# Splitting the front projection into a q/k part and a v/u part with its own semaphore, and moving the v/u matmuls and the current-score reduction later in the attention pipeline step

A Trainium2 kernel in raw Bass, reviewed for correctness before it was run.

## The reference

~~~python
import numpy as np
import jax
import jax.numpy as jnp
def _softmax(x, axis=-1):
    return jax.nn.softmax(x, axis=axis)
def _gelu(x):
    return jax.nn.gelu(x, approximate=True)
def _silu(x):
    return jax.nn.silu(x)
def _sigmoid(x):
    return jax.nn.sigmoid(x)
def _layernorm(x, axis=-1, eps=1e-05):
    m = jnp.mean(x, axis=axis, keepdims=True)
    v = jnp.var(x, axis=axis, keepdims=True)
    return (x - m) / jnp.sqrt(v + eps)
def _scatter_add(tgt, idx, src, axis=0):
    return tgt.at[idx].add(src)
def _segment_sum(src, seg, n):
    return jax.ops.segment_sum(src, seg, n)
kernel_name = 'mk_sandwich_d1_jaxref_r4_3758f4'
def setup_inputs(seed: int=0):
    np.random.seed(seed)
    _w = jnp.asarray
    def _L0_attn_setup():
        import jax, jax.numpy as jnp
        import numpy as np
        H_HEADS = 16
        SEG = 64
        EPS = 1e-06
        key = jax.random.key(seed)
        ks = jax.random.split(key, 6)
        B, T, D = (2, 1024, 256)
        sc = 1.0 / np.sqrt(D)
        return {'x': jax.random.normal(ks[0], (B, T, D), jnp.float32), 'norm_w': jnp.ones((D,), jnp.float32), 'Wq': jax.random.normal(ks[1], (D, D), jnp.float32) * sc, 'Wk': jax.random.normal(ks[2], (D, D), jnp.float32) * sc, 'Wv': jax.random.normal(ks[3], (D, D), jnp.float32) * sc, 'Wo': jax.random.normal(ks[4], (D, D), jnp.float32) * sc, 'Wu': jax.random.normal(ks[5], (D, D), jnp.float32) * sc}
    _L0_attn_in = _L0_attn_setup()
    def _L0_ffn_setup():
        import jax, jax.numpy as jnp
        import numpy as np
        H = 256
        I = 256
        E = 16
        K = 4
        LIMIT = 7.0
        ALPHA = 1.702
        EPS = 1e-05
        key = jax.random.key(seed)
        ks = jax.random.split(key, 8)
        x = jax.random.normal(ks[0], (2, 128, H), dtype=jnp.float32)
        norm_scale = jnp.ones((H,), dtype=jnp.float32)
        wg = jax.random.normal(ks[1], (H, E), dtype=jnp.float32) * 0.02
        bg = jax.random.normal(ks[2], (E,), dtype=jnp.float32) * 0.02
        w1 = jax.random.normal(ks[3], (E, H, 2 * I), dtype=jnp.float32) * 0.02
        b1 = jax.random.normal(ks[4], (E, 2 * I), dtype=jnp.float32) * 0.02
        w2 = jax.random.normal(ks[5], (E, I, H), dtype=jnp.float32) * 0.02
        b2 = jax.random.normal(ks[6], (E, H), dtype=jnp.float32) * 0.02
        return {'x': x, 'norm_scale': norm_scale, 'wg': wg, 'bg': bg, 'w1': w1, 'b1': b1, 'w2': w2, 'b2': b2}
    _L0_ffn_in = _L0_ffn_setup()
    _d = {'L0_attn_x': _L0_attn_in['x'], 'L0_attn_norm_w': _L0_attn_in['norm_w'], 'L0_attn_Wq': _L0_attn_in['Wq'], 'L0_attn_Wk': _L0_attn_in['Wk'], 'L0_attn_Wv': _L0_attn_in['Wv'], 'L0_attn_Wo': _L0_attn_in['Wo'], 'L0_attn_Wu': _L0_attn_in['Wu'], 'L0_ffn_norm_scale': _L0_ffn_in['norm_scale'], 'L0_ffn_wg': _L0_ffn_in['wg'], 'L0_ffn_bg': _L0_ffn_in['bg'], 'L0_ffn_w1': _L0_ffn_in['w1'], 'L0_ffn_b1': _L0_ffn_in['b1'], 'L0_ffn_w2': _L0_ffn_in['w2'], 'L0_ffn_b2': _L0_ffn_in['b2']}
    _x0 = _d['L0_attn_x']
    _d['L0_attn_x'] = jax.random.normal(jax.random.fold_in(jax.random.key(seed), 1), (2, 2048, 256), dtype=_x0.dtype)
    del _x0
    return _d
def reference(L0_attn_x, L0_attn_norm_w, L0_attn_Wq, L0_attn_Wk, L0_attn_Wv, L0_attn_Wo, L0_attn_Wu, L0_ffn_norm_scale, L0_ffn_wg, L0_ffn_bg, L0_ffn_w1, L0_ffn_b1, L0_ffn_w2, L0_ffn_b2):
    def _L0_attn_ref(x, norm_w, Wq, Wk, Wv, Wo, Wu):
        import jax, jax.numpy as jnp
        import numpy as np
        H_HEADS = 16
        SEG = 64
        EPS = 1e-06
        B, T, D = x.shape
        H = H_HEADS
        dk = D // H
        N = T // SEG
        xn = x * jax.lax.rsqrt(jnp.mean(x * x, axis=-1, keepdims=True) + EPS) * norm_w
        def proj(W):
            return (xn @ W.T).reshape(B, T, H, dk)
        q, k, v = (proj(Wq), proj(Wk), proj(Wv))
        pq = jax.nn.elu(q) + 1.0
        pk = jax.nn.elu(k) + 1.0
        pqc = pq.reshape(B, N, SEG, H, dk)
        pkc = pk.reshape(B, N, SEG, H, dk)
        vc = v.reshape(B, N, SEG, H, dk)
        S_chunk = jnp.einsum('bnchk,bnchv->bnhkv', pkc, vc)
        S_cum = jnp.cumsum(S_chunk, axis=1)
        S_excl = S_cum - S_chunk
        boundary_states = S_cum
        inter = jnp.einsum('bnchk,bnhkv->bnchv', pqc, S_excl)
        tri = jnp.tril(jnp.ones((SEG, SEG), x.dtype))
        A = jnp.einsum('bnchk,bndhk->bnhcd', pqc, pkc) * tri
        intra = jnp.einsum('bnhcd,bndhv->bnchv', A, vc)
        zk = pkc.sum(axis=2)
        z_excl = jnp.cumsum(zk, axis=1) - zk
        z = z_excl[:, :, None] + jnp.cumsum(pkc, axis=2)
        denom = jnp.einsum('bnchk,bnchk->bnch', pqc, z) + EPS
        attn_out = ((inter + intra) / denom[..., None]).reshape(B, T, D) @ Wo.T
        x_out = x + attn_out
        xc = x.reshape(B, N, SEG, D)
        m_stack = xc.mean(axis=2)
        counts = jnp.arange(1, SEG + 1, dtype=x.dtype)[None, None, :, None]
        m_current = (jnp.cumsum(xc, axis=2) / counts).reshape(B, T, D)
        causal_mask = (jnp.arange(T) // SEG)[:, None] > jnp.arange(N)[None, :]
        u = x @ Wu.T
        scale = 1.0 / jnp.sqrt(jnp.asarray(D, x.dtype))
        sc_cached = jnp.einsum('btd,bnd->btn', u, m_stack) * scale
        sc_cached = jnp.where(causal_mask[None], sc_cached, -jnp.inf)
        sc_cur = jnp.sum(u * m_current, axis=-1, keepdims=True) * scale
        attn_w = jax.nn.softmax(jnp.concatenate([sc_cached, sc_cur], axis=-1), axis=-1)
        gates_cached = attn_w[..., :N]
        gate_current = attn_w[..., N:]
        h_retrieved = jnp.einsum('btn,bthk,bnhkv->bthv', gates_cached, pq, boundary_states).reshape(B, T, D)
        retrieval_scale = 1.0
        return gate_current * x_out + retrieval_scale * h_retrieved
    def _L0_ffn_ref(x, norm_scale, wg, bg, w1, b1, w2, b2):
        import jax, jax.numpy as jnp
        import numpy as np
        H = 256
        I = 256
        E = 16
        K = 4
        LIMIT = 7.0
        ALPHA = 1.702
        EPS = 1e-05
        shape = x.shape
        xf = x.reshape(-1, shape[-1])
        xn = xf * jax.lax.rsqrt(jnp.mean(xf * xf, axis=-1, keepdims=True) + EPS) * norm_scale
        logits = xn @ wg + bg
        vals, idx = jax.lax.top_k(logits, K)
        gates = jax.nn.softmax(vals, axis=-1)
        gate_full = jnp.einsum('tke,tk->te', jax.nn.one_hot(idx, E, dtype=gates.dtype), gates)
        h = jnp.einsum('th,ehd->etd', xn, w1) + b1[:, None, :]
        a = jnp.minimum(h[..., ::2], LIMIT)
        b = jnp.clip(h[..., 1::2], -LIMIT, LIMIT)
        s = a * jax.nn.sigmoid(ALPHA * a) * (b + 1.0)
        y = jnp.einsum('eti,eih->eth', s, w2) + b2[:, None, :]
        t = jnp.einsum('eth,te->th', y, gate_full)
        return x + t.reshape(shape)
    x = L0_attn_x
    x = x + _layernorm(_L0_attn_ref(_layernorm(x, axis=-1), L0_attn_norm_w, L0_attn_Wq, L0_attn_Wk, L0_attn_Wv, L0_attn_Wo, L0_attn_Wu), axis=-1)
    x = x + _layernorm(_L0_ffn_ref(_layernorm(x, axis=-1), L0_ffn_norm_scale, L0_ffn_wg, L0_ffn_bg, L0_ffn_w1, L0_ffn_b1, L0_ffn_w2, L0_ffn_b2), axis=-1)
    return x
_drawn_inputs = setup_inputs
def setup_inputs(seed=0):
    import zlib
    import numpy as np
    out = dict(_drawn_inputs(seed))
    spreads = {'L0_attn_norm_w': (1.0, 0.2), 'L0_ffn_norm_scale': (1.0, 0.6)}
    factors = {'L0_attn_Wu': 4.224,
     'L0_ffn_wg': 4.835,
     'L0_ffn_bg': 8.0,
     'L0_ffn_w1': 4.676,
     'L0_ffn_b1': 8.0,
     'L0_ffn_w2': 4.537,
     'L0_ffn_b2': 26.988}
    for name, (base, spread) in spreads.items():
        noise = np.random.default_rng([zlib.crc32(name.encode()), seed]).standard_normal(out[name].shape)
        drawn = base * np.exp(spread * noise) if base else spread * noise
        out[name] = jnp.asarray(drawn.astype(out[name].dtype))
    for name, factor in factors.items():
        out[name] = (out[name] * factor).astype(out[name].dtype)
    return out
~~~

## The kernel before

This version passed the check below.

Parts that the change does not touch are left out, as marked.

~~~python
from contextlib import ExitStack
import numpy as np
import concourse.bass as bass
from concourse import mybir
P = 128
F32 = mybir.dt.float32
I32 = mybir.dt.int32
U32 = mybir.dt.uint32
F32R = mybir.dt.float32r
BF16 = mybir.dt.bfloat16
ALU = mybir.AluOpType
ACT = mybir.ActivationFunctionType
AX_X = mybir.AxisListType.X
ds = bass.ds
B, T, D = 2, 2048, 256
H, DK, SEG = 16, 16, 64
NT = T // P
NTT = B * NT
NSEG = T // SEG
DC = D // P
G = 4
HV = DK + 1
HG = H // 2
SW = 2 * HG * HV
RING = 8
E, TOPK, INNER = 16, 4, 256
CAP = B * T + P
WRING = 3
EW = 3 * 2 * 2 * INNER
WPIECES = 6
AREN = 15360
PASS = WRING * EW + 8 * D
NBLK = B * T * TOPK // P + E
IDCOL = D + E
ROW = 276
QT4 = 4
NQ = NT // QT4
SEGT = 4
TURNS = [-(-(2 * i + 1) // SEGT) for i in range(NT)]
NTURN = sum(TURNS)
PER_BATCH = 308
CREDIT = 2
LN_EPS, ATT_RMS_EPS, DEN_EPS, FFN_RMS_EPS = 1e-5, 1e-6, 1e-6, 1e-5
LIMIT, ALPHA = 7.0, 1.702
C_IDENT = 0
C_CAUSAL = C_IDENT + P
C_MEANS = C_CAUSAL + SEG
C_SEGMEAN = C_MEANS + P
C_HEADS = C_SEGMEAN + 2
C_SCORE = C_HEADS + HG * HV
C_BEFORE = C_SCORE + NT * (NSEG + 1)
C_IOTA = C_BEFORE + P
C_BASE = C_IOTA + E
C_TOK = C_BASE + E
C_BLK = C_TOK + NTT
C_SLOT = C_BLK + 2
C_ALL = C_SLOT + E
def constants():
# ... lines 59 to 65 left out
    c[:, C_HEADS:C_HEADS + HG * HV] = (p[:, None] // DK) == (np.arange(HG * HV)[None] // HV)
    score = np.zeros((P, NT, NSEG + 1), np.float32)
    for i in range(NT):
        seg = 2 * i + p // SEG
        score[:, i, :NSEG] = np.where(seg[:, None] > np.arange(NSEG)[None], 0.0, -1e30)
    c[:, C_SCORE:C_BEFORE] = score.reshape(P, -1)
    c[:, C_BEFORE:C_BEFORE + P] = p[:, None] < p[None]
# ... lines 73 to 81 left out
def program(nc, x_in, norm_w, Wq, Wk, Wv, Wo, Wu, norm_scale, wg, bg, w1, b1, w2, b2,
            const_in, fill_in, out, lists, sums, parts_dram, split_dram):
    with ExitStack() as ctx:
        def sb(name, shape, dt=F32):
            return ctx.enter_context(nc.sbuf_tensor(name, shape, dt))
        def sem(name):
            return ctx.enter_context(nc.semaphore(name))
        PS = ctx.enter_context(nc.psum_tensor("PS", [P, 8, 512], F32))
# ... lines 90 to 93 left out
        XO = sb("XO", [P, NT, D])
        arena = sb("arena", [P, AREN])
        with nc.sbuf_tensor("passes", [P, PASS], F32) as passes:
            pass
        products = sb("products", [P, PASS], F32R)
        PQT = arena[:, 0:4096].rearrange("p (i c t) -> p i c t", i=NT, c=2)
        SB = arena[:, 4096:4096 + NSEG * SW].rearrange("p (n c w) -> p n c w", n=NSEG, c=2)
        FS = arena[:, 0:NTT * D].rearrange("p (t d) -> p t d", t=NTT)
        spare = {"arena": 4096 + NSEG * SW, "passes": 0}
        def early(shape, where="passes"):
            n = int(np.prod(shape))
# ... lines 105 to 110 left out
        SC = early([NT, NSEG + 1], "arena")
        WT = early([DC, 4 * D])
# ... lines 113 to 122 left out
        MV = sb("MV", [P, NTT, 2])
        RS = sb("RS", [P, NTT])
        RR = sb("RR", [P, NTT])
        tmpS = sb("tmpS", [P, NTT])
        sqS = sb("sqS", [P, NTT])
        XS = early([2, D])
        MT = early([DC, NSEG])
        VM = early([DC, NSEG])
        XT = early([2, DC, P])
        MC = early([2, D])
        EX = sb("EX", [P, 2, 2 * D])
        RL = sb("RL", [P, 2, 2 * D])
        PF = sb("PF", [P, 2, 2, H, 32])
        V1 = sb("V1", [P, 2, H, HV])
        QT = sb("QT", [P, 2, G, P])
        F2 = early([2, 2, D])
        Q2 = early([2, 2, P])
        KT = early([2, G, P])
        AM = early([2, G * G, SEG]).rearrange("p b (j g) c -> p b j g c", j=G)
        SX = early([4, 2, HG * HV])
        AN = sb("AN", [P, 2, D])
        rden = sb("rden", [P, 2, H])
        ANT = early([2, DC, P])
        SCS = early([2, NSEG + 1])
# ... lines 147 to 150 left out
        NM = sb("NM", [P, NTT])
        LG = sb("LG", [P, QT4, E])
        M8 = sb("M8", [P, QT4, 8])
        I8 = sb("I8", [P, QT4, 8], U32)
        TV = sb("TV", [P, QT4, TOPK])
        TI = sb("TI", [P, QT4, TOPK])
        HN = EX[:].rearrange("p b (k d) -> p (b k) d", d=D)
        XNT = QT[:].rearrange("p b g t -> p (b g t)").rearrange("p (i c t) -> p i c t", i=QT4, c=DC)
        RLf = RL[:].rearrange("p b w -> p (b w)")
        OH = RLf[:, 0:QT4 * TOPK * E].rearrange("p (i j e) -> p i j e", j=TOPK, e=E)
        OT = RLf[:, 256:256 + QT4 * TOPK * E].rearrange("p (i j e) -> p i j e", j=TOPK, e=E)
        ST = RLf[:, 512:512 + 6 * NTT].rearrange("p (t s) -> p t s", t=NTT)
        MK = sb("MK", [P, QT4, E])
# ... lines 164 to 166 left out
        PR = sb("PR", [P, QT4, E])
        CNT = sb("CNT", [P, E])
        POSF = sb("POSF", [P, QT4, TOPK])
        POS = sb("POS", [P, NT, TOPK], I32)
        TOKI = sb("TOKI", [P, NTT], I32)
        RW = sb("RW", [P, NT, ROW])
        XR = RW[:, 0:RING]
# ... lines 174 to 177 left out
        cmp = sb("cmp", [P, 2, E])
        cmq = sb("cmq", [P, 2, E])
        blkE, blkC, blkR = sb("blkE", [P, 2]), sb("blkC", [P, 2]), sb("blkR", [P, 2])
        tabE = sb("tabE", [1, NBLK], I32)
        tabR = sb("tabR", [1, NBLK], I32)
        tabW = arena[0:1, NTT * D:NTT * D + NBLK].bitcast(I32)
        AHEAD = RING - 2
        tabA = arena[0:1, NTT * D + NBLK + E:NTT * D + 2 * NBLK + E].bitcast(I32)
        tabD = arena[0:1, NTT * D + NBLK:NTT * D + NBLK + E].bitcast(I32)
        blkW = sb("blkW", [P, 2])
        padF = sb("padF", [1, E])
        padR = sb("padR", [1, E], I32)
        b1s = arena[0:E, 6144:6144 + 2 * INNER]
        b2s = arena[0:E, 7168:7168 + D]
        bh = arena[0:E, 2048:2048 + 1152].bitcast(BF16).rearrange("e (k n) -> e k n", k=3)
        bres = arena[0:E, 4096:4096 + 1536].rearrange("e (k n) -> e k n", k=2)
        b1h = XO[0:3].rearrange("k i d -> k (i d)").bitcast(BF16).rearrange("k (e n) -> k e n", e=E)
        b2h = PF[0:3].rearrange("k a b h w -> k (a b h w)").bitcast(BF16).rearrange("k (e n) -> k e n", e=E)
        operands = products[:, WRING * EW:PASS]
        XRT = operands[:, 0:4 * D].rearrange("p (b h c t) -> p b h c t", b=2, h=2, c=DC)
        sTh, sTl = (operands[:, k * D:(k + 2) * D].rearrange("p (b c t) -> p b c t", b=2, c=DC)
                    for k in (4, 6))
        FO = products[:, 0:NTT * D].bitcast(F32).rearrange("p (t d) -> p t d", t=NTT)
        hA, hS = EX[:, :, 0:INNER], EX[:, :, INNER:2 * INNER]
        hB, sS = RL[:, :, 0:INNER], RL[:, :, INNER:2 * INNER]
        YS = AN
        (const_in_s, weights_in, x_in_s, bias_in, small_in) = map(
            sem, ("const_loaded", "weights_loaded", "x_loaded", "bias_loaded", "small_loaded"))
        wt_ready, wt_copied = sem("wt_ready"), sem("wt_copied")
        prep, sqrt_asked, sqrt_done = sem("prep_done"), sem("sqrt_asked"), sem("sqrt_done")
        dve = sem("dve_order")
        names = ("xs0_ready", "mean_ready", "mean_copied", "vm_ready", "vm_copied",
                 "xs_ready", "front_T_ready", "xT_copied", "mcur_copied", "proj_ready", "exp_done",
                 "relu_done", "v_copied", "score_taken", "feat_ready", "qkT_ready", "qT_copied",
                 "kT_copied", "q_stored", "state0_ready", "state0_kept", "scores_ready", "masked",
                 "raw_score_ready", "raw_score_read", "state1_ready", "state1_kept", "states_stored", "attn_ready", "attn_normed",
                 "attnT_ready", "attnT_copied", "wo_ready", "xo_done", "score_stored",
                 "gate_arg", "gate_exp", "gates_ready", "z_ready", "z_used", "combined",
                 "xn_ready", "xnT_ready", "xnT_copied", "sum_asked", "sum_normed", "q2_kept", "roots_ready", "rows_sent", "logit_ready", "logit_used",
                 "h_ready", "top_arg", "top_exp", "mask_ready", "rank_ready", "routed")
        S = {n: sem(n) for n in names}
        h_out = sem("h_stored")
        sc_out = sem("scattered")
        pad_out, table_ready = sem("fill_stored"), sem("table_ready")
        blocks_ready, blocks_T_ready = sem("blocks_ready"), sem("blocks_T_ready")
        w_in = sem("expert_weights")
        raw_in, split_made, split_out = sem("raw_piece_loaded"), sem("piece_split"), sem("piece_stored")
        biasq = sem("bias_parts")
        biasd = sem("bias_moved")
        xr_in = [sem(f"rows_loaded_{k}") for k in range(RING)]
        enames = ("xrT_ready", "xrT_copied", "hid_ready", "lin_ready", "sig_ready", "gate_lin_ready",
                  "s_ready", "sT_ready", "sT_copied", "xrT_low", "sT_low", "y_ready", "y_scaled", "sum_added", "result_ready")
        S.update({n: sem(n) for n in enames})
        added = [sem("even_block_added"), sem("odd_block_added")]
        sums_joined = sem("sums_joined")
        f_in = [sem(f"sums_loaded_{k}") for k in range(4)]
        fout = sem("out_stored")
        seeded = sem("seeded")
        ordD, ordB = sem("order_den"), sem("order_batch")
        ord3, ord4, ord5 = sem("order_stats"), sem("order_sum"), sem("order_top")
        ordE, final_asked, final_normed = sem("order_expert"), sem("final_roots"), sem("final_normed")
        turns = sem("waits_met")
        def met(eng):
            eng.sem_inc(turns, 1)
        def done(eng, name, count):
# ... lines 243 to 325 left out
            sp.wait_ge(split_out, 16 * 3 * E + 16)
            for e in range(WRING):
                load_weights(e)
            with sp.Fori((B - 1) * NQ, B * NQ - 1) as n:
                store_normed(n)
            store_normed(B * NQ - 1)
            done(sp, "xnT_copied", B * NT // 2)
            sp.dma_start(b1h, parts_dram[:, :, 0:2 * INNER]).then_inc(biasd, 16)
            sp.dma_start(b2h, parts_dram[:, :, 2 * INNER:3 * INNER]).then_inc(biasd, 16)
            sp.wait_ge(table_ready, 1)
            sp.wait_ge(small_in, 64)
            sp.dma_start(lists[E * CAP:E * CAP + P, :], fill[:].bitcast(F32)).then_inc(pad_out, 16)
            store_fill(sp, 0, E // 2)
            sp.wait_ge(pad_out, 16 * (E + 5))
            sp.wait_ge(sc_out, 16 * TOPK * NTT)
            for k in range(RING):
                load_rows(sp, k, k)
            for e in range(WRING, E):
                blocks = sp.value_load(tabD[0:1, e - WRING:e - WRING + 1], min_val=0, max_val=NBLK)
                sp.wait_ge(S["y_ready"], blocks + CREDIT)
                load_weights(e)
            done(sp, "sum_added", NBLK)
            for k in range(4):
                for dst, src in zip((FS, FO), sums_v):
                    sp.dma_start(dst[:, 8 * k:8 * k + 8, :], src[:, 8 * k:8 * k + 8, :]).then_inc(f_in[k], 16)
            for m in range(NTT // 4):
                done(sp, "result_ready", 4 * m + 4)
                sp.dma_start(out_v[4 * m * P:4 * (m + 1) * P, :].rearrange("(t p) d -> p t d", p=P),
                             FS[:, 4 * m:4 * m + 4]).then_inc(fout, 16)
            sp.wait_ge(fout, 16 * (NTT // 4))
        @block.tensor
        def _(pe):
            for n in ("mean_ready", "vm_ready", "front_T_ready", "proj_ready", "qkT_ready", "state0_ready",
                      "state1_ready", "raw_score_ready", "scores_ready", "attn_ready", "attnT_ready", "wo_ready", "z_ready",
                      "xnT_ready", "logit_ready", "rank_ready", "xrT_ready", "hid_ready", "sT_ready", "y_ready"):
                pe.sem_inc(S[n], CREDIT)
            pe.sem_inc(seeded, 1)
            pe.wait_ge(seeded, 5)
            pe.wait_ge(const_in_s, 16)
            pe.wait_ge(weights_in, 96)
            for k in range(5):
                for oc in range(DC):
                    for c in range(DC):
                        w = Wun[:, oc, c * P:(c + 1) * P] if k == 4 else wraw[:, k, oc, c * P:(c + 1) * P]
                        last = pe.transpose(PS[:, k, c * D + oc * P:c * D + (oc + 1) * P], w, ident)
                last.then_inc(wt_ready, 1)
            pe.wait_ge(wt_copied, 5 * DC)
            def pass0(b):
                for i in range(NT):
                    done(pe, "xs0_ready", b * NT + i + 1)
                    for c in range(DC):
                        last = pe.matmul(PS[:, c, 2 * i:2 * i + 2], lhsT=XO[:, i, c * P:(c + 1) * P],
                                         rhs=const[:, C_SEGMEAN:C_SEGMEAN + 2], start=True, stop=True)
                inc(last, "mean_ready")
                done(pe, "mean_copied", b + 1)
                for c in range(DC):
                    for oc in range(DC):
                        last = pe.matmul(PS[:, 2, c * NSEG:(c + 1) * NSEG], lhsT=Wun[:, oc, c * P:(c + 1) * P],
                                         rhs=MT[:, oc, :], start=(oc == 0), stop=(oc == DC - 1))
                inc(last, "vm_ready")
                done(pe, "vm_copied", b + 1)
                pe.matmul(PS[:, 7, 0:SW], lhsT=zeros[:, 0:P], rhs=zeros[:], start=True, stop=False,
                          skip_group_check=True)
            def front_T(b, s, p):
                done(pe, "xs_ready", b * NT + s + 1)
                done(pe, "masked", b * NT + s - 1)
                for c in range(DC):
                    pe.transpose(PS[:, 2, c * P:(c + 1) * P], XS[:, p, c * P:(c + 1) * P], ident)
                inc(pe.matmul(PS[:, 2, D:2 * D], lhsT=const[:, C_MEANS:C_MEANS + P], rhs=XS[:, p],
                              start=True, stop=True), "front_T_ready")
            def project(b, s, p):
                t = b * NT + s
                done(pe, "xT_copied", t + 1)
                done(pe, "exp_done", t)
                done(pe, "relu_done", t)
                if not isinstance(s, int) or s >= 3:
                    done(pe, "xo_done", t - 2)
                done(pe, "v_copied", t)
                done(pe, "score_taken", t)
                done(pe, "attn_normed", t - 1)
                for c in range(DC):
                    last = pe.matmul(PS[:, 6, 272:272 + NSEG], lhsT=XT[:, p, c, :], rhs=VM[:, c, :],
                                     start=(c == 0), stop=(c == DC - 1))
                inc(last, "raw_score_ready")
                for half in range(2):
                    for c in range(DC):
                        last = pe.matmul(PS[:, 4 + half, :], lhsT=XT[:, p, c, :], rhs=WT[:, c, half * 512:half * 512 + 512],
                                  start=(c == 0), stop=(c == DC - 1))
                inc(last, "proj_ready")
            def features_T(b, s, p):
                t = b * NT + s
                done(pe, "feat_ready", t + 1)
                done(pe, "masked", t)
                for k in range(2):
                    for g in range(G):
                        pe.transpose(PS[:, k, g * P:(g + 1) * P],
                                     PF[:, p, k, 4 * g:4 * g + 4, :].rearrange("p h k -> p (h k)"), ident)
                for c in range(2):
                    last = pe.transpose(PS[:, 3, D + c * P:D + (c + 1) * P], F2[:, p, 0, c * P:(c + 1) * P], ident)
                inc(last, "qkT_ready")
            def state(b, s, p, seg):
                rows = slice(SEG * seg, SEG * seg + SEG)
                for c in range(2):
                    last = pe.matmul(PS[:, 7, c * HG * HV:(c + 1) * HG * HV],
                                     lhsT=F2[rows, p, 1, c * P:(c + 1) * P],
                                     rhs=V1[rows, p, HG * c:HG * (c + 1), :].rearrange("p h k -> p (h k)"),
                                     start=False, stop=False, skip_group_check=True)
                inc(last, f"state{seg}_ready")
            def scores(b, s, p):
                t = b * NT + s
                done(pe, "v_copied", t + 1)
                done(pe, "state1_kept", t)
                state(b, s, p, 0)
                done(pe, "qT_copied", t + 1)
                done(pe, "kT_copied", t + 1)
                done(pe, "q2_kept", t + 1)
                done(pe, "attnT_copied", t)
                for g in range(G):
                    for seg in range(2):
                        for j in range(G):
                            rows = slice(32 * j, 32 * j + 32)
                            toks = slice(SEG * seg, SEG * seg + SEG)
# ... lines 448 to 488 left out
                    inc(last, "xnT_ready")
            def logits(b, q):
                for pair in range(2):
                    done(pe, "xnT_copied", (b * NQ + q) * 2 + pair + 1)
                    for k in range(2):
                        for c in range(DC):
                            last = pe.matmul(PS[:, 6 + pair, k * E:(k + 1) * E], lhsT=XNT[:, 2 * pair + k, c, :],
                                             rhs=wgS[:, c, :], start=(c == 0), stop=(c == DC - 1))
                    inc(last, "logit_ready")
            def ranks(b, q):
                done(pe, "mask_ready", b * NQ + q + 1)
                pe.matmul(PS[:, 6, 0:QT4 * E], lhsT=beforeB[:], rhs=MKb[:].rearrange("p i e -> p (i e)"),
                          start=True, stop=False, skip_group_check=True)
                for i in range(QT4 - 1):
                    pe.matmul(PS[:, 6, (i + 1) * E:QT4 * E].rearrange("p (i e) -> p i e", e=E), lhsT=onesB[:],
                              rhs=MKb[:, i:i + 1, :].broadcast_to([P, QT4 - 1 - i, E]),
                              start=False, stop=False, skip_group_check=True)
                for i in range(QT4):
                    last = pe.matmul(PS[:, 7, 0:E], lhsT=onesB[:], rhs=MKb[:, i, :], start=(i == 0),
                                     stop=(i == QT4 - 1))
                inc(last, "rank_ready")
            with pe.Fori(0, B) as b:
                pass0(b)
                def step(s, par, inner=False):
                    n, f, k, w = parts(s, inner)
                    if f:
                        project(b, s, par)
                    if k:
                        if f:
                            done(pe, "xT_copied", b * NT + s + 1)
                            done(pe, "mcur_copied", b * NT + s + 1)
                        scores(b, s - 1, 1 - par)
                    if w:
                        if f:
                            done(pe, "exp_done", b * NT + s + 1)
                            done(pe, "relu_done", b * NT + s + 1)
                        out_proj(b, s - 2, par)
                    if n:
                        front_T(b, s + 1, 1 - par)
                    if k:
                        attend(b, s - 1, 1 - par, f)
                    if f:
                        features_T(b, s, par)
                    if k:
                        attended_T(b, s - 1, 1 - par)
                front_T(b, 0, 0)
                steps(pe, step)
                done(pe, "gates_ready", b + 1)
                done(pe, "q_stored", (b + 1) * NT)
                done(pe, "states_stored", (b + 1) * NT)
                done(pe, "xo_done", (b + 1) * NT)
                turn = 0
                for i in range(NT):
                    q = i // QT4 - 1
                    routing = q >= 0 and i % QT4 == QT4 - 1
                    for k in range(TURNS[i]):
                        if turn >= 3:
                            done(pe, "z_used", b * NTURN + turn - 2)
                        for c in range(2):
                            last = pe.matmul(PS[:, 2 * (turn % 3) + c, :], lhsT=PQT[:, i, c, :],
                                             rhs=SB[:, SEGT * k:SEGT * (k + 1), c, :].rearrange(
                                                 "p n (h v) -> p n h v", h=HG)[:, :, :, 0:DK],
                                             start=True, stop=True)
                        inc(last, "z_ready")
                        turn += 1
# ... lines 554 to 622 left out
                if j <= 1 and (inner or k >= 1):
                    values[j - 1] = block_values(k - 1)
                if inner or k >= 1:
                    expert_out(k - 1, (j + 1) % 2, values[j - 1])
            def round_of_blocks(k, m, inner):
                values = {}
                for j in range(2 * RING):
                    block_step(k + j, m, j, inner, values)
            turn_rows(0, 0, 0)
            turn_rows(1, 0, 1)
            hidden(0, 0, block_values(0))
            round_of_blocks(0, 0, False)
            with pe.Fori(1, NBLK // (2 * RING) - 1) as m:
                round_of_blocks(2 * RING * m, 2 * m, True)
            round_of_blocks(NBLK - 2 * RING, NBLK // RING - 2, False)
            expert_out(NBLK - 1, 1, block_values(NBLK - 1))
        @block.scalar
        def _(act):
            for n in ("xT_copied", "mcur_copied", "exp_done", "relu_done", "v_copied", "kT_copied", "attnT_copied",
                      "gate_exp", "xnT_copied", "h_ready", "sum_normed", "q2_kept", "states_stored", "q_stored", "top_exp", "xrT_copied", "sT_copied", "sig_ready", "y_scaled"):
                act.sem_inc(S[n], CREDIT)
            act.sem_inc(seeded, 1)
            act.wait_ge(seeded, 5)
            def root(asked, n):
                act.wait_ge(sqrt_asked, asked)
                nc.scalar.activation(sqS[:, 0:n], tmpS[:, 0:n], ACT.Sqrt).then_inc(sqrt_done, 1)
            root(1, NTT)
            root(2, NTT)
            with act.Fori(0, B) as b:
                def enter(s, par):
                    t = b * NT + s
                    done(act, "front_T_ready", t + 1)
                    done(act, "proj_ready", t - 1)
                    inc(nc.scalar.copy(XT[:, par], PS[:, 2, 0:D].rearrange("p (c t) -> p c t", c=DC)), "xT_copied")
                    done(act, "score_taken", t - 1)
                    inc(nc.scalar.copy(MC[:, par], PS[:, 2, D:2 * D]), "mcur_copied")
                def step(s, par, inner=False):
                    n, f, k, w = parts(s, inner)
                    t = b * NT + s
                    if f:
                        done(act, "proj_ready", t + 1)
                        done(act, "feat_ready", t - 1)
                        met(act)
                        r = RR[:, ds(t, 1)]
                        inc(nc.scalar.activation(EX[:, par], PS[:, 4, :], ACT.Exp, scale=r), "exp_done")
                        inc(nc.scalar.activation(RL[:, par], PS[:, 4, :], ACT.Relu, scale=r), "relu_done")
                        done(act, "score_taken", t + 1)
                        done(act, "attn_ready", t - 1)
                        met(act)
                        inc(nc.scalar.activation(V1[:, par, :, 0:DK], PS[:, 5, 0:D].rearrange("p (h v) -> p h v", h=H),
                                                 ACT.Copy, scale=r), "v_copied")
                    if n:
                        enter(s + 1, 1 - par)
                    if f:
                        done(act, "qkT_ready", t + 1)
                        done(act, "scores_ready", t - 1)
                        done(act, "attn_ready", t - 1)
                        inc(nc.scalar.copy(KT[:, par], PS[:, 1, :].rearrange("p (g t) -> p g t", g=G)), "kT_copied")
                        if k:
                            done(act, "attnT_ready", t)
                        inc(nc.scalar.copy(Q2[:, par], PS[:, 3, D:2 * D].rearrange("p (c t) -> p c t", c=2)), "q2_kept")
                    if k:
                        done(act, "attnT_ready", t)
                        done(act, "state1_kept", t)
                        done(act, "wo_ready", t - 2)
                        inc(nc.scalar.copy(ANT[:, 1 - par], PS[:, 3, 0:D].rearrange("p (c t) -> p c t", c=DC)),
                            "attnT_copied")
                        met(act)
                        inc(nc.scalar.copy(arena[:, ds((s - 1) * (2 * SW) + 4096, 2 * SW)],
                                           SX[:, 2 - 2 * par:4 - 2 * par].rearrange("p s c w -> p (s c w)")),
                            "states_stored")
                    if f:
                        done(act, "q2_kept", t + 1)
                        met(act)
                        inc(nc.scalar.copy(arena[:, ds(s * D, D)], Q2[:, par].rearrange("p c t -> p (c t)")),
                            "q_stored")
                act.wait_ge(biasd, 16)
                enter(0, 0)
                steps(act, step)
# ... lines 702 to 787 left out
        def _(v):
            order = [0]
            def own(ins):
                order[0] += 1
                ins.then_inc(dve, 1)
                v.wait_ge(dve, order[0])
            for n in ("raw_score_read", "xs0_ready", "mean_copied", "vm_copied", "xs_ready", "score_taken", "feat_ready", "qT_copied",
                      "state0_kept", "state1_kept", "masked", "attn_normed", "xo_done", "gate_arg", "gates_ready",
                      "z_used", "combined", "xn_ready", "sum_asked", "roots_ready", "logit_used", "top_arg", "mask_ready", "routed",
# ... lines 797 to 815 left out
            for k in range(5):
                v.wait_ge(wt_ready, k + 1)
                for c in range(DC):
                    src = PS[:, k, c * D:(c + 1) * D]
                    if k < 3:
                        ins = v.tensor_scalar(WT[:, c, k * D:(k + 1) * D], src, nw[:, c:c + 1], None, ALU.mult)
                    elif k == 3:
                        ins = v.tensor_copy(WoT[:, c, :], src)
                    else:
                        ins = v.tensor_copy(WT[:, c, 3 * D:4 * D], src)
                    ins.then_inc(wt_copied, 1)
            v.wait_ge(x_in_s, 16 * B)
# ... lines 828 to 859 left out
            with v.Fori(0, B) as b:
                local = [0]
                def own_b(ins, wait=True):
                    local[0] += 1
                    ins.then_inc(ordB, 1)
                    if wait:
                        v.wait_ge(ordB, b * PER_BATCH + local[0])
                def root_b(dst, n, arg, k):
                    arg.then_inc(sqrt_asked, 1)
                    v.wait_ge(sqrt_done, 3 * NQ * b + 3 + k)
                    own_b(v.reciprocal(dst, sqS[:, 0:n]))
                for i in range(NT):
                    t = b * NT + i
                    inc(v.tensor_scalar(XO[:, i, :], tile(X2, t), MV[:, ds(t, 1), 0:1].rearrange("p o d -> p (o d)"),
                                        RS[:, ds(t, 1)], ALU.subtract, ALU.mult), "xs0_ready")
                done(v, "mean_ready", b + 1)
                inc(v.tensor_copy(MT[:], PS[:, 0:DC, 0:NSEG]), "mean_copied")
                done(v, "vm_ready", b + 1)
                inc(v.tensor_copy(VM[:], PS[:, 2, 0:DC * NSEG].rearrange("p (c n) -> p c n", c=DC)), "vm_copied")
                done(v, "attn_ready", b * NT)
                done(v, "states_stored", b * NT)
                own_b(v.memset(SX[:, 3], 0.0))
                def enter(s, par):
                    done(v, "front_T_ready", b * NT + s - 1)
                    inc(v.tensor_copy(XS[:, par], tile(XO, s)), "xs_ready")
                def step(s, par, inner=False):
                    n, f, k, w = parts(s, inner)
                    t = b * NT + s
                    q = 1 - par
                    heads = const[:, C_HEADS:C_HEADS + HG * HV].unsqueeze(1).broadcast_to([P, 2, HG * HV])
                    state = PS[:, 7, 0:SW].rearrange("p (c w) -> p c w", c=2)
                    if f:
                        done(v, "raw_score_ready", t + 1)
                        inc(v.tensor_copy(SCS[:, par, 0:NSEG], PS[:, 6, 272:272 + NSEG]), "raw_score_read")
                        done(v, "proj_ready", t + 1)
                        done(v, "mcur_copied", t + 1)
                        inc(v.tensor_tensor_reduce(MC[:, par], PS[:, 5, D:2 * D], MC[:, par], 1.0, 0.0, ALU.mult,
                                                   ALU.add, SCS[:, par, NSEG:NSEG + 1]), "score_taken")
                    if k:
                        done(v, "state0_ready", t)
                        done(v, "states_stored", t - 2)
                        done(v, "attn_ready", t - 1)
                        inc(v.tensor_tensor(SX[:, 2 * q], state, heads, ALU.mult), "state0_kept")
                    if n:
                        enter(s + 1, q)
                    if f:
                        done(v, "relu_done", t + 1)
                        done(v, "qkT_ready", t - 1)
                        done(v, "state1_ready", t - 1)
                        ex, rl = (x[:, par].rearrange("p (h w) -> p h w", w=DK) for x in (EX, RL))
                        v.scalar_tensor_tensor(F2[:, par].rearrange("p k w -> p (k w)"), EX[:, par], 1.0, RL[:, par],
                                               ALU.min, ALU.add)
                        inc(v.scalar_tensor_tensor(PF[:, par].rearrange("p k h w -> p (k h) w")[:, :, 0:DK], ex, 1.0,
                                                   rl, ALU.min, ALU.add), "feat_ready")
                    if k:
                        done(v, "scores_ready", t)
                        causal = const[:, C_CAUSAL:C_CAUSAL + SEG].unsqueeze(1).broadcast_to([P, G * G, SEG])
                        inc(v.tensor_tensor(AM[:, q], PS[:, 0:G, 0:G * SEG].rearrange("p j (g c) -> p j g c", g=G),
                                            causal.rearrange("p (j g) c -> p j g c", j=G), ALU.mult), "masked")
                        done(v, "state1_ready", t)
                        inc(v.tensor_tensor(SX[:, 2 * q + 1], state, heads, ALU.mult), "state1_kept")
                    if w:
                        done(v, "wo_ready", t - 1)
                        xo = tile(XO, s - 2)
                        inc(v.tensor_tensor(xo, PS[:, 4, 0:D], xo, ALU.add), "xo_done")
                    if k:
                        done(v, "attn_ready", t)
                        o = PS[:, 6, 0:H * HV].rearrange("p (h c) -> p h c", h=H)
                        v.tensor_scalar(rden[:, q], o[:, :, DK], DEN_EPS, None, ALU.add).then_inc(ordD, 1)
                        v.wait_ge(ordD, 2 * t - 1)
                        v.reciprocal(rden[:, q], rden[:, q]).then_inc(ordD, 1)
                        v.wait_ge(ordD, 2 * t)
                        done(v, "attnT_ready", t - 2)
                        inc(v.tensor_tensor(AN[:, q].rearrange("p (h v) -> p h v", h=H), o[:, :, 0:DK],
                                            rden[:, q].unsqueeze(2).broadcast_to([P, H, DK]), ALU.mult), "attn_normed")
                    if f:
                        done(v, "qkT_ready", t + 1)
                        inc(v.tensor_copy(QT[:, par], PS[:, 0, :].rearrange("p (g t) -> p g t", g=G)), "qT_copied")
                        done(v, "score_taken", t + 1)
                        inc(v.tensor_scalar(tile(SC, s), SCS[:, par], 1.0, None, ALU.mult), "score_stored")
                enter(0, 0)
                steps(v, step)
                done(v, "score_stored", (b + 1) * NT)
                flat = SC[:].rearrange("p i n -> p (i n)")
                own_b(v.scalar_tensor_tensor(flat, flat, 1.0 / 16.0, const[:, C_SCORE:C_BEFORE], ALU.mult, ALU.add))
                own_b(v.tensor_reduce(red[:], SC[:], AX_X, ALU.max))
                inc(v.tensor_tensor(SC[:], SC[:], red[:].unsqueeze(2).broadcast_to([P, NT, NSEG + 1]),
                                    ALU.subtract), "gate_arg")
                done(v, "gate_exp", b + 1)
                own_b(v.tensor_reduce(red[:], SC[:], AX_X, ALU.add))
                own_b(v.reciprocal(red[:], red[:]))
                inc(v.tensor_tensor(SC[:], SC[:], red[:].unsqueeze(2).broadcast_to([P, NT, NSEG + 1]),
                                    ALU.mult), "gates_ready")
                done(v, "gates_ready", b + 1)
# ... lines 954 to 1053 left out
                for i in range(NT):
                    sums2 = [XO[:, i, :], AN[:, i % 2]]
                    last_in = [("order", local[0] + 1), None]
                    own_b(v.tensor_scalar(sums2[0], sums2[0], SC[:, i, NSEG:NSEG + 1], None, ALU.mult), False)
                    for k in range(TURNS[i]):
                        done(v, "z_ready", b * NTURN + turn + 1)
# ... lines 1060 to 1249 left out
def kernel(**inputs):
# ... lines 1251 to 1257 left out
    for name, a in [(n, inputs[n]) for n in order] + [("consts", c), ("fill_rows", fill)]:
        a = np.ascontiguousarray(a)
        arrays[f"in_{name}"] = a
        args.append(nc.dram_tensor(f"in_{name}", a.shape, mybir.dt.from_np(a.dtype), kind="ExternalInput").ap())
    out = nc.dram_tensor("out", (B, T, D), F32, kind="ExternalOutput").ap()
    lists = nc.dram_tensor("lists", (E * CAP + P, ROW), F32, kind="Internal").ap()
    sums = [nc.dram_tensor(f"sums_{which}", (B * T + P, D), F32, kind="Internal").ap() for which in ("even", "odd")]
    split = nc.dram_tensor("split_weights", (E, P, EW), F32, kind="Internal").ap()
    parts = nc.dram_tensor("bias_parts", (3, E, 3 * INNER), BF16, kind="Internal").ap()
# ... lines 1267 to 1269 left out
~~~

## The change

The projection of each token tile filled banks 4 and 5 under a single `proj_ready`, so the q/k features could not start until the v/u half was also done and bank 5 was free. The change signals `proj_ready` after the q/k half alone and moves the v/u half to `project_vu`, placed after the previous tile's scores and signalled by the new `vu_ready`. ACT can then start exp and relu earlier, and DVE reaches the state mask, the next `XS` copy and the features before the current-score reduction. The waits that concern bank 5, `XT` and `MC` move to `vu_ready`.

~~~diff
--- before.py
+++ after.py
@@ -206,9 +206,9 @@
         wt_ready, wt_copied = sem("wt_ready"), sem("wt_copied")
         prep, sqrt_asked, sqrt_done = sem("prep_done"), sem("sqrt_asked"), sem("sqrt_done")
         dve = sem("dve_order")
         names = ("xs0_ready", "mean_ready", "mean_copied", "vm_ready", "vm_copied",
-                 "xs_ready", "front_T_ready", "xT_copied", "mcur_copied", "proj_ready", "exp_done",
+                 "xs_ready", "front_T_ready", "xT_copied", "mcur_copied", "proj_ready", "vu_ready", "exp_done",
                  "relu_done", "v_copied", "score_taken", "feat_ready", "qkT_ready", "qT_copied",
                  "kT_copied", "q_stored", "state0_ready", "state0_kept", "scores_ready", "masked",
                  "raw_score_ready", "raw_score_read", "state1_ready", "state1_kept", "states_stored", "attn_ready", "attn_normed",
                  "attnT_ready", "attnT_copied", "wo_ready", "xo_done", "score_stored",
@@ -354,9 +354,9 @@
                              FS[:, 4 * m:4 * m + 4]).then_inc(fout, 16)
             sp.wait_ge(fout, 16 * (NTT // 4))
         @block.tensor
         def _(pe):
-            for n in ("mean_ready", "vm_ready", "front_T_ready", "proj_ready", "qkT_ready", "state0_ready",
+            for n in ("mean_ready", "vm_ready", "front_T_ready", "proj_ready", "vu_ready", "qkT_ready", "state0_ready",
                       "state1_ready", "raw_score_ready", "scores_ready", "attn_ready", "attnT_ready", "wo_ready", "z_ready",
                       "xnT_ready", "logit_ready", "rank_ready", "xrT_ready", "hid_ready", "sT_ready", "y_ready"):
                 pe.sem_inc(S[n], CREDIT)
             pe.sem_inc(seeded, 1)
@@ -399,20 +399,25 @@
                 done(pe, "exp_done", t)
                 done(pe, "relu_done", t)
                 if not isinstance(s, int) or s >= 3:
                     done(pe, "xo_done", t - 2)
-                done(pe, "v_copied", t)
-                done(pe, "score_taken", t)
                 done(pe, "attn_normed", t - 1)
                 for c in range(DC):
                     last = pe.matmul(PS[:, 6, 272:272 + NSEG], lhsT=XT[:, p, c, :], rhs=VM[:, c, :],
                                      start=(c == 0), stop=(c == DC - 1))
                 inc(last, "raw_score_ready")
-                for half in range(2):
-                    for c in range(DC):
-                        last = pe.matmul(PS[:, 4 + half, :], lhsT=XT[:, p, c, :], rhs=WT[:, c, half * 512:half * 512 + 512],
-                                  start=(c == 0), stop=(c == DC - 1))
+                for c in range(DC):
+                    last = pe.matmul(PS[:, 4, :], lhsT=XT[:, p, c, :], rhs=WT[:, c, 0:512],
+                                     start=(c == 0), stop=(c == DC - 1))
                 inc(last, "proj_ready")
+            def project_vu(b, s, p):
+                t = b * NT + s
+                done(pe, "v_copied", t)
+                done(pe, "score_taken", t)
+                for c in range(DC):
+                    last = pe.matmul(PS[:, 5, :], lhsT=XT[:, p, c, :], rhs=WT[:, c, 512:1024],
+                                     start=(c == 0), stop=(c == DC - 1))
+                inc(last, "vu_ready")
             def features_T(b, s, p):
                 t = b * NT + s
                 done(pe, "feat_ready", t + 1)
                 done(pe, "masked", t)
@@ -517,8 +522,10 @@
                         if f:
                             done(pe, "xT_copied", b * NT + s + 1)
                             done(pe, "mcur_copied", b * NT + s + 1)
                         scores(b, s - 1, 1 - par)
+                    if f:
+                        project_vu(b, s, par)
                     if w:
                         if f:
                             done(pe, "exp_done", b * NT + s + 1)
                             done(pe, "relu_done", b * NT + s + 1)
@@ -651,9 +658,9 @@
             with act.Fori(0, B) as b:
                 def enter(s, par):
                     t = b * NT + s
                     done(act, "front_T_ready", t + 1)
-                    done(act, "proj_ready", t - 1)
+                    done(act, "vu_ready", t - 1)
                     inc(nc.scalar.copy(XT[:, par], PS[:, 2, 0:D].rearrange("p (c t) -> p c t", c=DC)), "xT_copied")
                     done(act, "score_taken", t - 1)
                     inc(nc.scalar.copy(MC[:, par], PS[:, 2, D:2 * D]), "mcur_copied")
                 def step(s, par, inner=False):
@@ -665,8 +672,9 @@
                         met(act)
                         r = RR[:, ds(t, 1)]
                         inc(nc.scalar.activation(EX[:, par], PS[:, 4, :], ACT.Exp, scale=r), "exp_done")
                         inc(nc.scalar.activation(RL[:, par], PS[:, 4, :], ACT.Relu, scale=r), "relu_done")
+                        done(act, "vu_ready", t + 1)
                         done(act, "score_taken", t + 1)
                         done(act, "attn_ready", t - 1)
                         met(act)
                         inc(nc.scalar.activation(V1[:, par, :, 0:DK], PS[:, 5, 0:D].rearrange("p (h v) -> p h v", h=H),
@@ -890,12 +898,8 @@
                     state = PS[:, 7, 0:SW].rearrange("p (c w) -> p c w", c=2)
                     if f:
                         done(v, "raw_score_ready", t + 1)
                         inc(v.tensor_copy(SCS[:, par, 0:NSEG], PS[:, 6, 272:272 + NSEG]), "raw_score_read")
-                        done(v, "proj_ready", t + 1)
-                        done(v, "mcur_copied", t + 1)
-                        inc(v.tensor_tensor_reduce(MC[:, par], PS[:, 5, D:2 * D], MC[:, par], 1.0, 0.0, ALU.mult,
-                                                   ALU.add, SCS[:, par, NSEG:NSEG + 1]), "score_taken")
                     if k:
                         done(v, "state0_ready", t)
                         done(v, "states_stored", t - 2)
                         done(v, "attn_ready", t - 1)
@@ -917,8 +921,13 @@
                         inc(v.tensor_tensor(AM[:, q], PS[:, 0:G, 0:G * SEG].rearrange("p j (g c) -> p j g c", g=G),
                                             causal.rearrange("p (j g) c -> p j g c", j=G), ALU.mult), "masked")
                         done(v, "state1_ready", t)
                         inc(v.tensor_tensor(SX[:, 2 * q + 1], state, heads, ALU.mult), "state1_kept")
+                    if f:
+                        done(v, "vu_ready", t + 1)
+                        done(v, "mcur_copied", t + 1)
+                        inc(v.tensor_tensor_reduce(MC[:, par], PS[:, 5, D:2 * D], MC[:, par], 1.0, 0.0, ALU.mult,
+                                                   ALU.add, SCS[:, par, NSEG:NSEG + 1]), "score_taken")
                     if w:
                         done(v, "wo_ready", t - 1)
                         xo = tile(XO, s - 2)
                         inc(v.tensor_tensor(xo, PS[:, 4, 0:D], xo, ALU.add), "xo_done")
~~~

## The check

The check is the build for the chip, then a run in the instruction-level simulator with its race detector on. The run must end, and the outputs must be finite and agree with the reference within bounds. The ways it can end:

A. it passes
B. a data race: two accesses to the same memory (SBUF, PSUM or DRAM) that nothing orders, a PSUM bank conflict among them
C. a semaphore race: a wait that different increments can meet, or an increment or clear that is not ordered with a wait and can change what the wait sees
D. deadlock or hang: instructions wait on each other for ever, whether the build finds the cycle, the simulator stops, or the run times out
E. NaN or inf turns up in an output or on the way
F. wrong values: finite, but they differ from the reference by more than the check allows
G. a read of memory that was never written or still holds another tile's data, or an access out of bounds
H. the build refuses the kernel: no space, an operand or instruction that the hardware rules do not allow, or a check of the builder such as low-precision accumulation
I. the chip stops the program with an error

## The review, before the run

**Bank 5.** `project_vu` writes it after `done(pe, "v_copied", t)` and `done(pe, "score_taken", t)`, so both readers of tile s-1 have finished. DVE reads columns D:2D after `vu_ready` t+1. ACT reads 0:D after `vu_ready` t+1 and `score_taken` t+1. The two readers stay apart. Safe.

**Bank 4.** `project` still waits `exp_done` t, `relu_done` t and `xo_done` t-2. `out_proj` still waits `exp_done` and `relu_done` t+1. Safe.

**Bank 6, columns 272:304.** `project` no longer waits `score_taken` t, which used to imply that the raw score of tile s-1 had been read. For s ≥ 2, `attn_normed` t-1 comes from DVE step s-1, after that step's `raw_score_read`. For s = 1, PE has already waited for tile 1's `xs_ready`, and DVE issues that copy after the raw-score copy. Safe.

**XT and MC.** `enter(s+1)` overwrites the buffers of tile s-1. It waits `vu_ready` t and `score_taken` t, and both counts cover tile s-1. Safe.

**SCS.** `score_stored` still waits `score_taken` t+1, which follows the raw copy on DVE. Safe.

**Semaphore counts.** `vu_ready` gets CREDIT from PE and one increment per tile, 32 in all. Every wait is t+1, or t-1 in terms of `enter`'s own t. Only PE increments it. The visible list gives about 120 semaphores, under the 256 on the core, of which some are reserved.

**Deadlock.**
- In step s, PE runs project, scores(s-1), `project_vu`, `out_proj`, `front_T`.
- ACT stops at `vu_ready` t+1 only after exp and relu. `scores` needs only ACT results from step s-1.
- DVE reaches `vu_ready` t+1 after `masked` and `state1_kept`, which PE can satisfy without `score_taken` t+1.
- Step 0 also drains: raw score, `XS` copy, features, `vu_ready`, `score_taken`, V1 copy. No cycle was found.

**Bank 2: the place of least trust.** `front_T` puts the transposes in 0:D and the running mean in D:2D. ACT reads them with two copies: `XT` (`xT_copied`), then `MC` (`mcur_copied`). The next `front_T` must come after both reads, yet its own waits are only `xs_ready` and `masked`.

For s ≥ 1 PE waits `mcur_copied` explicitly, but that line sits under `if k:` ahead of `scores`. At s = 0 there is no previous tile, so k is false and the wait is skipped.

Before the change, step 0 was covered indirectly. DVE waited `done(v, "mcur_copied", t + 1)` for the reduction, and only then ran `enter(s + 1, q)`, which increments `xs_ready`. So `xs_ready` = b·NT+2 implied that tile 0's `MC` copy was complete.

Now the reduction and its wait come after `enter`. Step 0 with b = 0 goes as follows:
- PE `project(0)` waits `xT_copied` 1, which is incremented before the `MC` copy.
- PE `project_vu(0)` waits `v_copied` 0 and `score_taken` 0, met by the credit.
- DVE waits `raw_score_ready` 1, copies `SCS`, waits `front_T_ready` 0, copies `XS` and raises `xs_ready` to 2. It never looks at ACT.
- PE `front_T(1)` waits `xs_ready` 2 and `masked` 0, then writes `PS[:, 2, 0:2*D]`.

Nothing orders ACT's `inc(nc.scalar.copy(MC[:, par], PS[:, 2, D:2 * D]), "mcur_copied")` for tile 0 before that write. It is a write after read on the same bytes. It is also a same-bank TensorE write against a ScalarE read, which the Trainium skill's page "PSUM — Partial Sum Buffer" says the hardware does not arbitrate. The same hole opens in batch 1.

In time the copy probably finishes long before `front_T(1)`, since the fp32 projections lie between. The values would then be right, but a detector that follows semaphore order should still report it. A `mcur_copied` wait on PE before `front_T(1)` would close it.

**Numerics and shapes.** The column slices 0:512 and 512:1024 equal the old halves, and the start/stop flags still bracket each bank's group. Nothing changes here.

Chances: A 13%, B 77%, C 2%, D 4%, E 0.5%, F 1.5%, G 1%, H 0.5%, I 0.5%.

Forecast: B

## The result

The version failed with a data race.

~~~text
PsumBankConflict: PSUM bank conflict (core 0): PE WRITE(PS) and the earlier Activation READ(PS) both use PSUM bank 2, partitions 0-31, and nothing orders them: the earlier instruction is Activation instruction #4 and engine PE is only synchronized with Activation instructions through #3. Two engines may not access one 2048-byte PSUM bank within the same 32-partition quadrant at the same time, reads included and whether or not their bytes overlap (here partitions 0-127 on Activation and 0-127 on PE): the bank is one single-ported RAM per partition and the hardware does not arbitrate. On trn2 the NEFF runs to completion and NRT reports TRAINIUM_NC_ERROR_TYPE_PSUM_COLLISION (NRT_EXEC_COMPLETED_WITH_ERR, code 1004), a colliding read can return corrupted data and a colliding Activation or DVE write is mostly dropped; measured for every pairing of a PE write, an Activation read or write and a DVE read or write in one block, clean across quadrants and across banks. Order the two with a semaphore wait, or put them on different banks. (neuron-cc's scheduler fences such pairs, in a pass concourse does not run; Tile serializes the accesses to each PSUM bank.)
Prior Instruction I-7413 : ACT TensorCopy wait:S[score_taken]>=R[Activation_tmp_7408] out=[dt.float32@passes_set+4224:[[11264, 128], [1, 256]]] in=[dt.float32@PS_set+1280:[[4096, 128], [1, 256]]]  update:S[mcur_copied]++1
Current Instruction I-923 :  PE Matmult wait:S[masked]>=R[PE_tmp_908] out=[dt.float32@PS_set+1024:[[4096, 128], [1, 128]]] in=[dt.float32@const_set:[[1196, 128], [1, 128]], dt.float32@passes_set+3328:[[11264, 128], [1, 128]]] start_tensor_calc=True stop_tensor_calc=True is_transpose=True tile_size=(128, 128) tile_position=(0, 0) 
~~~

## The repair

A later version passed the same check. Against the failing version:

~~~diff
--- before.py
+++ after.py
@@ -382,18 +382,19 @@
                     for oc in range(DC):
                         last = pe.matmul(PS[:, 2, c * NSEG:(c + 1) * NSEG], lhsT=Wun[:, oc, c * P:(c + 1) * P],
                                          rhs=MT[:, oc, :], start=(oc == 0), stop=(oc == DC - 1))
                 inc(last, "vm_ready")
                 done(pe, "vm_copied", b + 1)
                 pe.matmul(PS[:, 7, 0:SW], lhsT=zeros[:, 0:P], rhs=zeros[:], start=True, stop=False,
                           skip_group_check=True)
             def front_T(b, s, p):
                 done(pe, "xs_ready", b * NT + s + 1)
+                done(pe, "mcur_copied", b * NT + s)
                 done(pe, "masked", b * NT + s - 1)
                 for c in range(DC):
                     pe.transpose(PS[:, 2, c * P:(c + 1) * P], XS[:, p, c * P:(c + 1) * P], ident)
                 inc(pe.matmul(PS[:, 2, D:2 * D], lhsT=const[:, C_MEANS:C_MEANS + P], rhs=XS[:, p],
                               start=True, stop=True), "front_T_ready")
             def project(b, s, p):
                 t = b * NT + s
                 done(pe, "xT_copied", t + 1)
                 done(pe, "exp_done", t)
~~~

## Why

**The two accesses.** The later instruction is a PE transpose writing `PS_set+1024` with 128 columns, which is bank 2, columns 0:128. It is therefore the first (c = 0) transpose of `front_T`. The earlier one is the ACT copy that updates `mcur_copied`, reading `PS_set+1280`, 256 columns, which is `PS[:, 2, D:2 * D]`.

**Which trip.** `XS`, `MT`, `VM`, `XT` and `MC` are allocated one after another. If `early` packs them, `MC` begins 512 + 64 + 64 + 512 = 1152 elements after `XS`. The copy writes `passes_set+4224` and the transpose reads `passes_set+3328`. Only an `XS` base of 3072 fits both: 4224 is `MC[:, 0]` and 3328 is `XS[:, 1]`. Parities 0 and 1 match tile 0's `MC` copy and `front_T` of tile 1.

The tool's numbers agree. ACT's first data instructions are the two `root` activations, then `enter(0, 0)`'s `XT` copy and `MC` copy. Counted from 1, the `MC` copy is #4 and the `XT` copy is #3, so this is batch 0.

**Why nothing orders them.** PE's order with ACT here comes from `done(pe, "xT_copied", t + 1)` in `project`, which reaches #3 only. `front_T` itself waits on `xs_ready` and `masked`. For s = 1 the `masked` count is b·NT + 0, which tile 0 does nothing to meet. PE's explicit `mcur_copied` wait stands under `if k:` before `scores`. In step 0 there is no previous tile, so it is skipped.

Before the change, `xs_ready` carried the missing order. DVE ran `done(v, "mcur_copied", t + 1)` and the reduction, and only then `enter(s + 1, q)`, which raises `xs_ready`. The change moved that wait below `enter`. Of step 0's reads on DVE, tile 1's `xs_ready` now follows the raw-score copy and the `XS` copy itself. The raw copy waits for `raw_score_ready`, which PE raises after waiting on `xT_copied`. Through it PE learns nothing about #4.

From step 1 on, the `if k:` wait still covers `front_T`, so only the first step of a batch is exposed. Batch 1 has the same code path; no run above shows a report for it.

**The repair.** It is one line in `front_T`: `done(pe, "mcur_copied", b * NT + s)`. Before tile s is written to bank 2, the copies of tiles 0 to s-1 of this batch and all of the previous batch must be complete. For s = 1 that count includes tile 0's `MC` copy. The `XT` copy of the same tile is already covered by the `xT_copied` wait in `project`, so both of ACT's reads of bank 2 are covered.

This is a real order between reader and writer, so it cures the race rather than silencing the check, and the version passed. For s ≥ 2 it repeats the count already waited for under `if k:`. It adds no cycle: in `enter`, the `MC` copy waits on its own tile's `front_T_ready` and on earlier `vu_ready` and `score_taken` counts, none of which needs the next `front_T`, and the version ran to its end.

The repair leaves `project_vu`, the `vu_ready` waits in ACT and DVE and the moved reduction untouched. The split itself was not at fault, only the order that the reduction's old place had supplied.

**Not settled.** The report shows missing order, not overlap in time. Whether the outputs of the failing version would have been right is not shown.

## On a chip

It could do harm: the Trainium skill's page "PSUM — Partial Sum Buffer" says that a TensorE write and a ScalarE read in one bank and quadrant at the same time are not arbitrated, give status 1004 and mostly return wrong data to the reader. Here the `MC` copy comes right after the `XT` copy that releases PE, and six matmuls (two for the raw score, four for the projection) and two DVE copies lie before the write, so by the code an overlap looks unlikely, though nothing excludes it. No chip run is shown.

## The review in hindsight

The review was right in letter, place and mechanism. The deciding step was to ask, for bank 2, what ordered the next `front_T` after the `MC` copy once the reduction had moved. It compared the old and new positions of the DVE wait relative to `enter(s + 1, q)`, then tried the first trip: "At s = 0 there is no previous tile, so k is false and the wait is skipped." The line it proposed, a `mcur_copied` wait on PE before `front_T(1)`, is what the repair adds inside `front_T`.

The review's wording holds for `front_T` as a whole; the reported pair is narrower. The review calls it first "a write after read on the same bytes" and only second a same-bank conflict. The reported transpose writes elements 1024 to 1151 while the copy reads 1280 to 1535, so the bytes are disjoint and the bank rule alone triggers. The same bytes are overwritten two PE instructions later, by the means matmul into `PS[:, 2, D:2 * D]`.

## What to carry to other kernels

When a wait is moved later in one engine's program, list every semaphore that engine raises between the old and the new place: other engines may have relied on those increments to carry the moved wait. Then check the first trip of each pipelined loop separately, because a wait guarded by the existence of a previous tile is absent there. Check PSUM order by bank, not by bytes: the reported pair touched disjoint columns of one bank.
